# A change to a kernel

A Trainium2 kernel in Tile. Each change is traced through the code before it is run; then its result is given, and at the end why.

## The inputs

From the reference program:

~~~python
kernel_name = 'mk_seq_postln_d4_jaxref_r8_f5fa50'
~~~

The reference program's inputs, by name, type and shape:

~~~text
L0_attn_data: float32 [4, 1024, 128]
L0_attn_W1: float32 [1, 128]
L0_attn_b1: float32 [128]
L0_attn_W2: float32 [256, 128]
L0_ffn_w1: float32 [512, 128]
L0_ffn_b1: float32 [512]
L0_ffn_w2: float32 [128, 512]
L0_ffn_b2: float32 [128]
L1_attn_Wq: float32 [128, 1024]
L1_attn_bq: float32 [1024]
L1_attn_Wk: float32 [128, 1024]
L1_attn_bk: float32 [1024]
L1_attn_Wv: float32 [128, 1024]
L1_attn_bv: float32 [1024]
L1_attn_Wo: float32 [1024, 128]
L1_attn_bo: float32 [128]
L1_ffn_W_fc: float32 [512, 128]
L1_ffn_ln_w: float32 [512]
L1_ffn_ln_b: float32 [512]
L1_ffn_W_proj: float32 [128, 512]
L2_attn_Wq: float32 [128, 128]
L2_attn_Wk: float32 [128, 128]
L2_attn_Wv: float32 [128, 128]
L2_attn_Wo: float32 [128, 128]
L2_attn_Wf1: float32 [128, 8]
L2_attn_Wf2: float32 [8, 128]
L2_attn_Wg1: float32 [128, 8]
L2_attn_Wg2: float32 [8, 128]
L2_attn_norm_weight: float32 [128]
L2_ffn_W1: float32 [4, 128, 512]
L2_ffn_b1: float32 [4, 512]
L2_ffn_W2: float32 [4, 512, 128]
L2_ffn_b2: float32 [4, 128]
L2_ffn_Wu: float32 [128, 1]
L2_ffn_bu: float32 [1]
L3_attn_W_in: float32 [256, 128]
L3_attn_W_dt: float32 [16, 128]
L3_attn_b_dt: float32 [16]
L3_attn_W_B: float32 [1024, 128]
L3_attn_W_C: float32 [1024, 128]
L3_attn_W_out: float32 [128, 128]
L3_attn_A_log: float32 [16]
L3_ffn_W_up: float32 [64, 1024]
L3_ffn_A_up: float32 [64, 64, 32]
L3_ffn_B_up: float32 [64, 64, 32]
L3_ffn_scale_up: float32 [1]
L3_ffn_bias_up: float32 [4096]
L3_ffn_W_down: float32 [64, 4096]
L3_ffn_A_down: float32 [64, 32, 64]
L3_ffn_B_down: float32 [64, 32, 64]
L3_ffn_scale_down: float32 [1]
L3_ffn_bias_down: float32 [1024]
~~~

## The kernel

This version passes the check below. Parts that the changes do not touch are left out, as marked.

~~~python
from contextlib import ExitStack
import numpy as np
import concourse.bass as bass
import concourse.tile as tile
from concourse import mybir
from concourse._compat import with_exitstack
F32 = mybir.dt.float32
I32 = mybir.dt.int32
U32 = mybir.dt.uint32
AF = mybir.ActivationFunctionType
ALU = mybir.AluOpType
AX = mybir.AxisListType
PSUM = bass.MemoryType.PSUM
DRAM = bass.MemoryType.DRAM
P = 128
NB, SEQ, D = 4, 1024, 128
NG = 8
TPG = 4
GT = TPG * P
LN_EPS = 1e-5
WCOLS = 7296
BIG = 3.0e38
class Model:
    def __init__(self, ctx, tc, a, layers):
        self.tc, self.nc, self.a, self.layers = tc, tc.nc, a, layers
        self.n = 0
        self.const = ctx.enter_context(tc.tile_pool(name="const", bufs=1))
        self.wpool = ctx.enter_context(tc.tile_pool(name="weights", bufs=2))
        self.sm = ctx.enter_context(tc.tile_pool(name="small", bufs=4))
        self.ptr = ctx.enter_context(tc.tile_pool(name="ptr", bufs=1, space=PSUM))
        self.dram = ctx.enter_context(tc.tile_pool(name="scratch", bufs=1, space=DRAM))
        self.w = {}
    def t(self, pool, shape, tag, dtype=F32, bufs=None):
        self.n += 1
        return pool.tile(list(shape), dtype, name=f"{tag}_{self.n}", tag=tag, bufs=bufs)
    def load_weights(self, layer):
        nc, a = self.nc, self.a
        slot = self.t(self.wpool, [P, WCOLS], "w")
        at = 0
        out = {}
        queues = [nc.sync, nc.scalar]
        def put(name, src, cols, rows=P, bcast=False, inner=None, start=0):
            nonlocal at
            if start == 0:
                out[name] = slot[:, at : at + cols]
                at += cols
            dst = out[name][start : start + rows]
            if inner:
                dst = dst.rearrange("p (c d) -> p c d", d=inner)
            if bcast:
                src = src.to_broadcast([rows, cols])
            queues[0].dma_start(dst, src)
            queues.reverse()
        if layer == 0:
            put("W1", a["a0_W1"], 1)
            put("b1", a["a0_b1"], 1)
            put("W2", a["a0_W2"].rearrange("(c p) d -> p c d", p=P), 256, inner=D)
        elif layer == 1:
            put("w1T", a["f0_w1T"], 512)
            put("w2T", a["f0_w2T"].rearrange("(c p) d -> p c d", p=P), 512, inner=D)
            put("b1", a["f0_b1"], 4)
            put("b2", a["f0_b2"], D, bcast=True)
        elif layer == 2:
            for n in "qkv":
                put("W" + n, a["a1_W" + n], 1024)
                put("b" + n, a["a1_b" + n], 1024, bcast=True)
            put("Wo", a["a1_Wo"].rearrange("(c p) d -> p c d", p=P), 1024, inner=D)
            put("bo", a["a1_bo"], D, bcast=True)
        elif layer == 3:
            put("fcT", a["f1_fcT"], 512)
            put("prT", a["f1_prT"].rearrange("(c p) d -> p c d", p=P), 512, inner=D)
            put("lnw", a["f1_lnw"], 4)
            put("lnb", a["f1_lnb"], 4)
        elif layer == 4:
            for n in ("Wq", "Wk", "Wv", "Wo"):
                put(n, a["a2_" + n], D)
            put("fg1", a["a2_fg1"], 64)
            put("fg2", a["a2_fg2"], D, rows=64)
            put("nw", a["a2_nw"], 1)
            put("sel", a["c_sel"], 8 * P)
# ... lines 81 to 89 left out
        elif layer == 6:
# ... lines 91 to 98 left out
            put("bd", a["c_bd"], P)
        elif layer == 7:
            put("Wup", a["f3_Wup"], 512)
            put("sup", a["f3_sup"], 1, bcast=True)
            put("sdn", a["f3_sdn"], 1, bcast=True)
            put("bup", a["f3_bup"], 64, rows=64)
            put("bup", a["f3_bup"], 64, rows=64, start=64)
            put("bdn", a["f3_bdn"], 32, rows=32)
            for s in (32, 64, 96):
                put("bdn", a["f3_bdn"], 32, rows=32, start=s)
            put("Wdn", a["f3_Wdn"], 4096, rows=64)
            put("Wdn", a["f3_Wdn"], 4096, rows=64, start=64)
            for n, c in (("ex4", P), ("ex2", P), ("g4", 32), ("g2", 64), ("i32", 1), ("i64", 1), ("m4", 2), ("m2", 2)):
                put(n, a["c_" + n], c)
        assert at <= WCOLS, at
        self.w[layer] = out
    def start(self):
        nc, a = self.nc, self.a
        self.ident = self.t(self.const, [P, P], "ident")
        nc.sync.dma_start(self.ident, a["c_ident"])
        self.ones = self.t(self.const, [P, P], "ones")
        nc.vector.memset(self.ones, 1.0)
        self.neghalf = self.t(self.const, [P, TPG], "neghalf")
        nc.vector.memset(self.neghalf, -0.5)
        self.x = [self.t(self.const, [P, TPG, D], f"x{g}") for g in range(NG)]
        self.xTb = [self.t(self.const, [P, SEQ], f"xT{b}") for b in range(NB)]
        for g in range(NG):
            nc.sync.dma_start(
                self.x[g], a["x"][g * GT : (g + 1) * GT].rearrange("(j p) d -> p j d", p=P)
            )
    def xT(self, g):
        return self.xTb[g // 2][:, (g % 2) * GT : (g % 2) * GT + GT]
    def transpose_group(self, dst, src, copy):
        nc = self.nc
        ps = self.t(self.ptr, [P, GT], "tr")
        for j in range(TPG):
            nc.tensor.transpose(ps[:, j * P : (j + 1) * P], src[:, j, :], self.ident)
        copy(dst, ps)
    def rstd(self, out, var, n, eps):
        nc = self.nc
        v = self.t(self.sm, [P, TPG], "rstd_v")
        nc.gpsimd.tensor_scalar_add(v[:, :n], var, eps)
        nc.gpsimd.tensor_tensor(out, v[:, :n], self.neghalf[:, :n], ALU.pow)
    def stats(self, r, n):
        nc = self.nc
        st = self.t(self.sm, [P, TPG, 6], "ln_st")
        mv = self.t(self.sm, [P, TPG, 2], "ln_mv")
        rs = self.t(self.sm, [P, TPG], "ln_rs")
        for j in range(n):
            nc.vector.bn_stats(st[:, j, :], r[:, j, :])
            nc.vector.bn_aggr(mv[:, j, :], st[:, j, :])
        self.rstd(rs[:, :n], mv[:, :n, 1], n, LN_EPS)
        return mv, rs
    def post_norm(self, g, r, last=False, copy=None):
        nc = self.nc
        mv, rs = self.stats(r, TPG)
        for j in range(TPG):
            nc.vector.tensor_scalar(
                self.x[g][:, j, :], r[:, j, :], mv[:, j, 0:1], rs[:, j : j + 1], ALU.subtract, ALU.mult
            )
        if last:
            nc.sync.dma_start(
                self.a["out"][g * GT : (g + 1) * GT].rearrange("(j p) d -> p j d", p=P), self.x[g]
            )
        else:
            self.transpose_group(self.xT(g), self.x[g], copy or nc.scalar.copy)
    def layer0(self):
        nc, tc, w = self.nc, self.tc, self.w[0]
        W2 = w["W2"].rearrange("p (c d) -> p c d", d=D)
        with ExitStack() as c:
            sb = c.enter_context(tc.tile_pool(name="l0", bufs=2))
            ps_sim = c.enter_context(tc.tile_pool(name="l0sim", bufs=4, space=PSUM))
            ps_o = c.enter_context(tc.tile_pool(name="l0o", bufs=1, space=PSUM))
            for b in range(NB):
# ... lines 173 to 186 left out
                for g in (2 * b, 2 * b + 1):
# ... lines 188 to 219 left out
                    self.post_norm(g, r)
    def softplus(self, z, e):
        nc = self.nc
        nc.scalar.activation(e, z, AF.Abs)
        nc.scalar.activation(e, e, AF.Exp, scale=-1.0)
        nc.scalar.activation(e, e, AF.Ln, bias=1.0)
        nc.vector.scalar_tensor_tensor(z, z, 0.0, e, ALU.max, ALU.add)
    def binarise(self, sb, ps_pool, wT, n, count):
        nc = self.nc
        cols = wT.shape[1] // n
# ... lines 230 to 245 left out
    def layer1(self):
# ... lines 247 to 249 left out
        with ExitStack() as c:
            sb = c.enter_context(tc.tile_pool(name="l1", bufs=2))
            ps_h = c.enter_context(tc.tile_pool(name="l1h", bufs=3, space=PSUM))
            ps_o = c.enter_context(tc.tile_pool(name="l1o", bufs=2, space=PSUM))
            self.binarise(sb, ps_h, w1T, 1, D)
            self.binarise(sb, ps_h, w["w2T"], 4, 512)
            for g in range(NG):
                hT = self.t(sb, [P, 4, GT], "hT")
                for f in range(4):
                    ps = self.t(ps_h, [P, GT], "h")
                    nc.tensor.matmul(ps, lhsT=w1T[:, f * P : (f + 1) * P], rhs=self.xT(g), start=True, stop=True)
                    nc.scalar.activation(hT[:, f, :], ps, AF.Gelu, bias=w["b1"][:, f : f + 1])
                po = self.t(ps_o, [P, TPG, D], "po")
                for j in range(TPG):
                    for f in range(4):
                        nc.tensor.matmul(
                            po[:, j, :], lhsT=hT[:, f, j * P : (j + 1) * P], rhs=w2T[:, f, :], start=(f == 0), stop=(f == 3)
                        )
                r = self.t(sb, [P, TPG, D], "r")
                nc.vector.tensor_tensor(r, po, self.over_tiles(w["b2"]), ALU.add)
                nc.vector.tensor_tensor(r, r, self.x[g], ALU.add)
                self.post_norm(g, r, copy=nc.vector.tensor_copy)
    def over_tiles(self, row):
        return row[:, None, :].to_broadcast([P, TPG, D])
    def layer2(self):
        nc, tc, w = self.nc, self.tc, self.w[2]
        Wo = w["Wo"].rearrange("p (c d) -> p c d", d=D)
        H, C, KB = 16, 64, 2
        with ExitStack() as c:
            cs = c.enter_context(tc.tile_pool(name="l2c", bufs=1))
            io = c.enter_context(tc.tile_pool(name="l2io", bufs=2))
            ev = c.enter_context(tc.tile_pool(name="l2e", bufs=3))
            ps_p = c.enter_context(tc.tile_pool(name="l2p", bufs=2, space=PSUM))
            ps_a = c.enter_context(tc.tile_pool(name="l2a", bufs=1, space=PSUM))
            lo0 = self.t(cs, [P, H, C], "lo0")
            hi0 = self.t(cs, [P, H, C], "hi0")
            for tt, v in ((lo0, -BIG), (hi0, BIG)):
                nc.gpsimd.memset(tt, 0.0)
                nc.gpsimd.memset(tt[:, :, 0:1], v)
            nc.vector.tensor_scalar_mul(w["bq"], w["bq"], 0.125)
            for g in range(NG):
                xb = self.t(io, [P, TPG, D], "xb")
                nc.gpsimd.tensor_tensor(xb, self.x[g], self.over_tiles(w["bo"]), ALU.add)
                r = self.t(io, [P, TPG, D], "r")
                for j in range(TPG):
                    xt = self.xT(g)[:, j * P : (j + 1) * P]
                    q = self.t(io, [P, C, H], "q")
                    v = self.t(io, [P, C, H], "v")
                    k = self.t(io, [P, H, C], "k")
                    for n, dst in (("q", q), ("k", k), ("v", v)):
                        for hb in range(2):
                            ps = self.t(ps_p, [P, 8, C], "pp")
                            cols = slice(hb * 512, (hb + 1) * 512)
                            nc.tensor.matmul(
                                ps.rearrange("p h c -> p (h c)"), lhsT=xt, rhs=w["W" + n][:, cols], start=True, stop=True
                            )
                            bias = w["b" + n][:, cols].rearrange("p (h c) -> p h c", c=C)
                            if n == "k":
                                nc.vector.tensor_tensor(dst[:, hb * 8 : hb * 8 + 8, :], ps, bias, ALU.add)
                            elif n == "q":
                                nc.vector.scalar_tensor_tensor(
                                    dst[:, :, hb * 8 : hb * 8 + 8].rearrange("p c h -> p h c"), ps, 0.125, bias, ALU.mult, ALU.add
                                )
                            else:
                                nc.vector.tensor_tensor(
                                    dst[:, :, hb * 8 : hb * 8 + 8].rearrange("p c h -> p h c"), ps, bias, ALU.add
                                )
                    hi = self.t(io, [P, H, C], "hi", bufs=1)
                    lo = self.t(io, [P, H, C], "lo", bufs=1)
                    m = self.t(io, [P, C, H], "m")
                    kf = k.rearrange("p h c -> p (h c)")
                    nc.vector.tensor_tensor_scan(
                        hi.rearrange("p h c -> p (h c)"), lo0.rearrange("p h c -> p (h c)"), kf, 0.0, ALU.add, ALU.max
                    )
                    nc.vector.tensor_tensor_scan(
                        lo.rearrange("p h c -> p (h c)"), hi0.rearrange("p h c -> p (h c)"), kf, 0.0, ALU.add, ALU.min
                    )
                    hi_c = hi.rearrange("p h c -> p c h")
                    nc.vector.tensor_tensor(m, q, lo.rearrange("p h c -> p c h"), ALU.mult)
                    nc.vector.tensor_tensor(hi_c, q, hi_c, ALU.mult)
                    nc.vector.tensor_tensor(m, m, hi_c, ALU.max)
                    num = self.t(ps_a, [P, 2, 32, H], "num")
                    den = self.t(ps_a, [P, 2, 32, H], "den")
                    kc = k.rearrange("p h c -> p c h")
                    for k0 in range(0, C, KB):
                        nq = C - k0
                        sh = [P, KB, nq, H]
                        e = self.t(ev, [P, KB, C, H], "e")[:, :, :nq, :]
                        o = self.t(ev, [P, KB, C, H], "o")[:, :, :nq, :]
                        nc.vector.tensor_tensor(
                            e,
                            q[:, None, k0:, :].to_broadcast(sh),
                            kc[:, k0 : k0 + KB, None, :].to_broadcast(sh),
                            ALU.mult,
                        )
                        nc.vector.tensor_tensor(e, e, m[:, None, k0:, :].to_broadcast(sh), ALU.subtract)
                        for kk in range(1, KB):
                            nc.vector.memset(e[:, kk, 0:kk, :], 0.0)
                        nc.scalar.activation(e, e, AF.Exp)
                        nc.vector.tensor_tensor(o, e, v[:, k0 : k0 + KB, None, :].to_broadcast(sh), ALU.mult)
                        for kk in range(KB):
                            kq = k0 + kk
                            for dst, src in ((den, e), (num, o)):
                                for hb in range(2):
                                    a0, a1 = max(kq, 32 * hb), 32 * hb + 32
                                    if a0 < a1:
                                        nc.tensor.matmul(
                                            dst[:, hb, a0 - 32 * hb :, :],
                                            lhsT=self.ident,
                                            rhs=src[:, kk, a0 - k0 : a1 - k0, :],
                                            start=(kq == 0),
                                            stop=(kq == a1 - 1),
                                        )
                    ns = self.t(ev, [P, C, H], "o")
                    ds = self.t(ev, [P, C, H], "e")
                    at = self.t(io, [P, H, C], "at", bufs=1)
                    nc.scalar.copy(ds, den.rearrange("p a c h -> p (a c) h"))
                    nc.scalar.copy(ns, num.rearrange("p a c h -> p (a c) h"))
                    nc.vector.reciprocal(ds, ds)
                    nc.vector.tensor_tensor(at.rearrange("p h c -> p c h"), ns, ds, ALU.mult)
                    atf = at.rearrange("p h c -> p (h c)").rearrange("p (c d) -> p c d", d=P)
                    aT = self.t(io, [P, 8, P], "aT", bufs=1)
                    for hb in range(2):
                        ps = self.t(ps_p, [P, 4, P], "pp")
                        for i in range(4):
                            nc.tensor.transpose(ps[:, i, :], atf[:, hb * 4 + i, :], self.ident)
                        nc.scalar.copy(aT[:, hb * 4 : hb * 4 + 4, :], ps)
                    po = self.t(ps_a, [P, D], "po")
                    for i in range(8):
                        nc.tensor.matmul(po, lhsT=aT[:, i, :], rhs=Wo[:, i, :], start=(i == 0), stop=(i == 7))
                    nc.vector.tensor_tensor(r[:, j, :], po, xb[:, j, :], ALU.add)
                self.post_norm(g, r)
    def ternary(self, sb, ps_pool, wT, tag):
        nc = self.nc
        s = self.t(self.sm, [P, 1], "ter_s")
        nc.vector.tensor_reduce(s, wT, AX.X, ALU.add, apply_absolute_value=True)
        pg = self.t(ps_pool, [P, GT], "h")
        nc.tensor.matmul(pg[:, 0:1], lhsT=self.ones, rhs=s, start=True, stop=True)
        hi = self.t(self.sm, [P, 1], "ter_hi")
        lo = self.t(self.sm, [P, 1], "ter_lo")
        nc.vector.tensor_scalar(hi, pg[:, 0:1], 1.0 / 65536, 1e-6, ALU.mult, ALU.add)
        nc.vector.tensor_scalar_mul(lo, hi, -0.5)
        nc.vector.tensor_scalar_mul(hi, hi, 0.5)
        neg = self.t(sb, [P, 512], tag, bufs=1)
        nc.vector.tensor_scalar(neg, wT, lo, None, ALU.is_lt)
        nc.vector.scalar_tensor_tensor(wT, wT, hi, neg, ALU.is_gt, ALU.subtract)
    def layer3(self):
        nc, tc, w = self.nc, self.tc, self.w[3]
        prT = w["prT"].rearrange("p (c d) -> p c d", d=D)
        with ExitStack() as c:
            sb = c.enter_context(tc.tile_pool(name="l3", bufs=2))
            ps_h = c.enter_context(tc.tile_pool(name="l3h", bufs=3, space=PSUM))
            ps_t = c.enter_context(tc.tile_pool(name="l3t", bufs=2, space=PSUM))
            ps_o = c.enter_context(tc.tile_pool(name="l3o", bufs=2, space=PSUM))
# ... lines 404 to 433 left out
    def layer4(self):
        nc, tc, w = self.nc, self.tc, self.w[4]
        sel = w["sel"].rearrange("p (v c) -> p v c", c=P)
        with ExitStack() as c:
            cs = c.enter_context(tc.tile_pool(name="l4c", bufs=1))
            sb = c.enter_context(tc.tile_pool(name="l4", bufs=2))
            ps_a = c.enter_context(tc.tile_pool(name="l4a", bufs=2, space=PSUM))
            ps_v = c.enter_context(tc.tile_pool(name="l4v", bufs=2, space=PSUM))
            ps_o = c.enter_context(tc.tile_pool(name="l4o", bufs=1, space=PSUM))
# ... lines 443 to 498 left out
                    nc.tensor.matmul(po[:, j, :], lhsT=og[:, j * P : (j + 1) * P], rhs=w["Wo"], start=True, stop=True)
# ... lines 500 to 502 left out
    def layer5(self):
# ... lines 504 to 507 left out
        with ExitStack() as c:
            sb = c.enter_context(tc.tile_pool(name="l5", bufs=2))
            ps_h = c.enter_context(tc.tile_pool(name="l5h", bufs=2, space=PSUM))
            ps_y = c.enter_context(tc.tile_pool(name="l5y", bufs=1, space=PSUM))
# ... lines 512 to 565 left out
    def layer6(self):
        nc, tc, w = self.nc, self.tc, self.w[6]
        H, N, HP = 16, 64, 8
        SL, U = w["SL"], w["U"]
        with ExitStack() as c:
            cs = c.enter_context(tc.tile_pool(name="l6c", bufs=1))
            sb = c.enter_context(tc.tile_pool(name="l6", bufs=2))
            ps_p = c.enter_context(tc.tile_pool(name="l6p", bufs=2, space=PSUM))
            ps_g = c.enter_context(tc.tile_pool(name="l6g", bufs=1, space=PSUM))
            ps_s = c.enter_context(tc.tile_pool(name="l6s", bufs=1, space=PSUM))
# ... lines 576 to 579 left out
            for g in range(NG):
                BT = self.t(sb, [P, 8, GT], "BT")
                CT = self.t(sb, [P, 8, GT], "CT")
# ... lines 583 to 598 left out
                A = self.t(sb, [P, TPG, H], "A")
                nc.vector.tensor_tensor(A, dt, negA[:, None, :].to_broadcast([P, TPG, H]), ALU.mult)
                X = self.t(sb, [P, TPG, H, HP], "X")
# ... lines 602 to 715 left out
                self.post_norm(g, r)
    def top2(self, sb, lg, expand, places, n, within, stride, mask):
        nc = self.nc
        l = self.t(sb, [P, 64], "lg")
# ... lines 720 to 730 left out
        sh = [P, n, 4]
# ... lines 732 to 737 left out
        rows = self.t(sb, [P, 64, 2], "rows", dtype=I32)
# ... lines 739 to 742 left out
        sh = [P, n, 2, 2]
# ... lines 744 to 747 left out
    def layer7(self):
# ... lines 749 to 751 left out
        with ExitStack() as c:
            cs = c.enter_context(tc.tile_pool(name="l7c", bufs=1))
            sb = c.enter_context(tc.tile_pool(name="l7", bufs=2))
            gb = c.enter_context(tc.tile_pool(name="l7g", bufs=8))
            ps_l = c.enter_context(tc.tile_pool(name="l7l", bufs=1, space=PSUM))
            ps_t = c.enter_context(tc.tile_pool(name="l7t", bufs=1, space=PSUM))
            ps_h = c.enter_context(tc.tile_pool(name="l7h", bufs=1, space=PSUM))
            ps_u = c.enter_context(tc.tile_pool(name="l7u", bufs=1, space=PSUM))
# ... lines 760 to 765 left out
            for b in range(NB):
# ... lines 767 to 837 left out
                for pq in range(8):
# ... lines 839 to 878 left out
                    )
                nc.sync.dma_start(
                    ys[b].rearrange("(g u) (i j) -> (u i) g j", u=32, j=32), ysb
                )
                for g in (2 * b, 2 * b + 1):
                    yt = self.t(sb, [P, TPG, D], "yt")
                    r = self.t(sb, [P, TPG, D], "r")
                    nc.sync.dma_start(
                        yt, ys[b][(g % 2) * GT : (g % 2) * GT + GT].rearrange("(j p) d -> p j d", p=P)
                    )
                    nc.vector.tensor_tensor(r, self.x[g], yt, ALU.add)
                    self.post_norm(g, r, last=True)
    def run(self):
        self.start()
        layers = list(self.layers)
        self.load_weights(layers[0])
        if layers[0] != 0:
            for g in range(NG):
                self.transpose_group(self.xT(g), self.x[g], self.nc.scalar.copy)
        for i, n in enumerate(layers):
            if i + 1 < len(layers):
                self.load_weights(layers[i + 1])
            getattr(self, f"layer{n}")()
        if layers[-1] != 7:
            for g in range(NG):
                self.nc.sync.dma_start(
                    self.a["out"][g * GT : (g + 1) * GT].rearrange("(j p) d -> p j d", p=P), self.x[g]
                )
@with_exitstack
def tile_model(ctx, tc, a, layers=range(8)):
    Model(ctx, tc, a, layers).run()
def arrays_of(i):
    f = {k: np.asarray(v) for k, v in i.items()}
    c = np.ascontiguousarray
    row = lambda v: c(np.reshape(v, (1, -1)))
    cols = lambda v: c(np.reshape(v, (-1, P)).T)
    a = {
        "x": c(f["L0_attn_data"].reshape(NB * SEQ, D)),
        "a0_W1": cols(f["L0_attn_W1"]),
        "a0_b1": cols(f["L0_attn_b1"]),
        "a0_W2": f["L0_attn_W2"],
        "f0_w1T": c(f["L0_ffn_w1"].T),
        "f0_w2T": c(f["L0_ffn_w2"].T),
        "f0_b1": cols(f["L0_ffn_b1"]),
        "f0_b2": row(f["L0_ffn_b2"]),
        "a1_Wo": f["L1_attn_Wo"],
# ... lines 925 to 935 left out
        "f2_bu": row(f["L2_ffn_bu"]),
        "a3_Wz": c(np.concatenate([f["L3_attn_W_in"].T, f["L3_attn_W_dt"].T], axis=1)),
        "a3_WB": c(f["L3_attn_W_B"].T),
        "a3_WC": c(f["L3_attn_W_C"].T),
        "a3_Wout": c(f["L3_attn_W_out"].T),
        "a3_bdt": row(f["L3_attn_b_dt"]),
        "a3_Alog": row(f["L3_attn_A_log"]),
        "f3_Wup": c(f["L3_ffn_W_up"].reshape(64, 8, D).transpose(2, 1, 0).reshape(D, 512)),
        "f3_Wdn": c(f["L3_ffn_W_down"].reshape(64, 64, 64).transpose(1, 2, 0).reshape(64, 4096)),
        "f3_sup": row(f["L3_ffn_scale_up"]),
        "f3_sdn": row(f["L3_ffn_scale_down"]),
        "f3_bup": c(f["L3_ffn_bias_up"].reshape(64, 64)),
        "f3_bdn": c(f["L3_ffn_bias_down"].reshape(32, 32)),
    }
    for n in "qkv":
        a["a1_W" + n] = f["L1_attn_W" + n]
        a["a1_b" + n] = row(f["L1_attn_b" + n])
    for n in ("Wq", "Wk", "Wv", "Wo"):
        a["a2_" + n] = f["L2_attn_" + n]
    fg1 = np.zeros((D, 64), np.float32)
    fg2 = np.zeros((64, D), np.float32)
    for s, n in ((0, "f"), (32, "g")):
        fg1[:, s : s + 8] = f[f"L2_attn_W{n}1"]
        fg2[s : s + 8] = f[f"L2_attn_W{n}2"]
    a["a2_fg1"], a["a2_fg2"] = fg1, fg2
    for n, s in (("up", "up"), ("dn", "down")):
        both = [f[f"L3_ffn_{m}_{s}"].transpose(0, 2, 1) for m in "AB"]
        t = np.concatenate(both, axis=2)
        a["f3_t" + n] = c(t.reshape(-1, t.shape[2]))
    p, q = np.arange(P)[:, None], np.arange(P)[None, :]
    k = {
        "ident": p == q,
        "SL": p > q,
        "U": p <= q,
        "blk": (p // 8 == q // 8) / 8.0,
        "sel": np.stack([(p // 8 == q // 8) & (q % 8 == v) for v in range(8)], 1).reshape(P, 8 * P) * 8**-0.5,
        "route": np.stack([(e - p[:, 0]) % 4 == n for e in range(4) for n in range(4)], 1),
        "bd": (q // 8) % 2 == p // 64,
        "ex4": p % 4 == q // 32,
        "ex2": p % 2 == q // 64,
        "g4": p // 4 == np.arange(32)[None, :],
        "g2": p // 2 == np.arange(64)[None, :],
        "i32": p % 32,
        "i64": p % 64,
        "m4": (p // 32) % 2 == np.arange(2)[None, :],
        "m2": p // 64 == np.arange(2)[None, :],
    }
    a.update({"c_" + n: c(np.asarray(v, np.float32)) for n, v in k.items()})
    return a
def kernel(**inputs):
# ... lines 986 to 989 left out
    for name, v in arrays_of(inputs).items():
        arrays[f"in_{name}"] = np.ascontiguousarray(v)
        aps[name] = nc.dram_tensor(f"in_{name}", v.shape, mybir.dt.from_np(v.dtype), kind="ExternalInput").ap()
    aps["out"] = nc.dram_tensor("out", (NB * SEQ, D), F32, kind="ExternalOutput").ap()
# ... lines 994 to 998 left out
~~~

## The check

Each version is built for the chip and then run in the instruction-level simulator with its race detector on. The run must end, and the outputs must be finite and agree with the reference within bounds. A version can fail by a data race, a semaphore race, a deadlock, NaN or inf, wrong values, a read of memory that it has not written, or a refusal by the build. The simulator fills memory that was never written with NaN and refuses most reads of bytes that still belong to an earlier tile. Tile gives a tile its slot at its first write; tiles of one tag take their slots in the order in which the code first writes them, while other ready work may be reordered; a deadlock over slots is found when the kernel is built.

## Change 1, to the kernel above

~~~diff
--- before.py
+++ after.py
@@ -18,14 +18,14 @@
 TPG = 4
 GT = TPG * P
 LN_EPS = 1e-5
-WCOLS = 7296
+SLOT = ("a", "b", "a", "b", "c", "d", "c", "d")
+WCOLS = {"a": 7296, "b": 1160, "c": 2872, "d": 5104}
 BIG = 3.0e38
 class Model:
-    def __init__(self, ctx, tc, a, layers):
-        self.tc, self.nc, self.a, self.layers = tc, tc.nc, a, layers
+    def __init__(self, ctx, tc, a):
+        self.tc, self.nc, self.a = tc, tc.nc, a
         self.n = 0
         self.const = ctx.enter_context(tc.tile_pool(name="const", bufs=1))
-        self.wpool = ctx.enter_context(tc.tile_pool(name="weights", bufs=2))
         self.sm = ctx.enter_context(tc.tile_pool(name="small", bufs=4))
         self.ptr = ctx.enter_context(tc.tile_pool(name="ptr", bufs=1, space=PSUM))
         self.dram = ctx.enter_context(tc.tile_pool(name="scratch", bufs=1, space=DRAM))
@@ -35,7 +35,8 @@
         return pool.tile(list(shape), dtype, name=f"{tag}_{self.n}", tag=tag, bufs=bufs)
     def load_weights(self, layer):
         nc, a = self.nc, self.a
-        slot = self.t(self.wpool, [P, WCOLS], "w")
+        kind = SLOT[layer]
+        slot = self.t(self.wpool, [P, WCOLS[kind]], "w" + kind)
         at = 0
         out = {}
         queues = [nc.sync, nc.scalar]
@@ -61,9 +62,10 @@
             put("b1", a["f0_b1"], 4)
             put("b2", a["f0_b2"], D, bcast=True)
         elif layer == 2:
-            for n in "qkv":
-                put("W" + n, a["a1_W" + n], 1024)
-                put("b" + n, a["a1_b" + n], 1024, bcast=True)
+            put("Wq", a["a1_Wq"], 1024)
+            put("bq", a["a1_bq"], 1024, bcast=True)
+            put("Wkv", a["a1_Wkv"], 2048)
+            put("bkv", a["a1_bkv"], 2048, bcast=True)
             put("Wo", a["a1_Wo"].rearrange("(c p) d -> p c d", p=P), 1024, inner=D)
             put("bo", a["a1_bo"], D, bcast=True)
         elif layer == 3:
@@ -110,7 +112,7 @@
             put("Wdn", a["f3_Wdn"], 4096, rows=64, start=64)
             for n, c in (("ex4", P), ("ex2", P), ("g4", 32), ("g2", 64), ("i32", 1), ("i64", 1), ("m4", 2), ("m2", 2)):
                 put(n, a["c_" + n], c)
-        assert at <= WCOLS, at
+        assert at <= WCOLS[kind], at
         self.w[layer] = out
     def start(self):
         nc, a = self.nc, self.a
@@ -118,6 +120,8 @@
         nc.sync.dma_start(self.ident, a["c_ident"])
         self.ones = self.t(self.const, [P, P], "ones")
         nc.vector.memset(self.ones, 1.0)
+        self.rep = self.t(self.const, [P, P], "rep")
+        nc.sync.dma_start(self.rep, a["c_rep"])
         self.neghalf = self.t(self.const, [P, TPG], "neghalf")
         nc.vector.memset(self.neghalf, -0.5)
         self.x = [self.t(self.const, [P, TPG, D], f"x{g}") for g in range(NG)]
@@ -271,114 +275,235 @@
                 self.post_norm(g, r, copy=nc.vector.tensor_copy)
     def over_tiles(self, row):
         return row[:, None, :].to_broadcast([P, TPG, D])
+    def l2_project(self, T):
+        nc, w = self.nc, self.w[2]
+        H, C, R = 16, 64, 4
+        NK = C // R
+        g, j = divmod(T, TPG)
+        xt = self.xT(g)[:, j * P : (j + 1) * P]
+        io, pp = self.l2io, self.l2pp
+        flat = lambda tt: tt.rearrange("p h c -> p (h c)")
+        q = self.t(io, [P, H, C], "q", bufs=1)
+        kv = self.t(io, [P, R, 2, H, NK], "kv", bufs=1)
+        jobs = [("Wq", "bq", hb, flat(q)[:, hb * 512 : (hb + 1) * 512]) for hb in range(2)]
+        jobs += [("Wkv", "bkv", i, kv[:, i].rearrange("p v h n -> p (v h n)")) for i in range(R)]
+        for wn, bn, i, dst in jobs:
+            ps = self.t(pp, [P, 512], "pp")
+            cols = slice(i * 512, (i + 1) * 512)
+            nc.tensor.matmul(ps, lhsT=xt, rhs=w[wn][:, cols], start=True, stop=True)
+            yield
+            if wn == "Wq":
+                nc.vector.scalar_tensor_tensor(dst, ps, 0.125, w[bn][:, cols], ALU.mult, ALU.add)
+            else:
+                nc.vector.tensor_tensor(dst, ps, w[bn][:, cols], ALU.add)
+        k = self.t(io, [P, H, C], "k", bufs=1)
+        nc.scalar.copy(k.rearrange("p h (n r) -> p r h n", r=R), kv[:, :, 0])
+        yield
+        yield
+        hi = self.t(io, [P, H, C], "hi", bufs=1)
+        lo = self.t(io, [P, H, C], "lo", bufs=1)
+        for out, base, op in ((hi, self.lo0, ALU.max), (lo, self.hi0, ALU.min)):
+            nc.vector.tensor_tensor_scan(flat(out), flat(base), flat(k), 0.0, ALU.add, op)
+            yield
+        nc.vector.tensor_tensor(lo, q, lo, ALU.mult)
+        nc.vector.tensor_tensor(hi, q, hi, ALU.mult)
+        nc.vector.tensor_tensor(lo, lo, hi, ALU.max)
+        self.l2tile = (flat(q), kv, flat(lo))
+        yield
+    def l2_spread(self, tile, u, out):
+        nc = self.nc
+        H, C, R, S = 16, 64, 4, 2
+        q, kv, m = tile
+        rep, sel = self.rep, self.rep[:, 0:32]
+        lot = lambda s: slice(32 * (S * u + s), 32 * (S * u + s) + 32)
+        kvr = []
+        for nh in range(2):
+            ps = self.t(self.l2kv, [P, 2, S, H, 8], "kvr")
+            for s in range(S):
+                for i in range(R):
+                    nc.tensor.matmul(
+                        ps[32 * i : 32 * i + 32, :, s],
+                        lhsT=sel[lot(s)],
+                        rhs=kv[lot(s), i, :, :, 8 * nh : 8 * nh + 8],
+                        start=True,
+                        stop=True,
+                    )
+            kvr.append(ps)
+            if nh == 0:
+                qr = self.t(self.l2io, [P, S, H, C], "qr")
+                mr = self.t(self.l2io, [P, S, H, C], "mr")
+                out += [qr, mr, kvr]
+                for dst, src in ((qr, q), (mr, m)):
+                    for s in range(S):
+                        df = dst[:, s].rearrange("p h c -> p (h c)")
+                        for hb in range(2):
+                            ps = self.t(self.l2pp, [P, 512], "pp")
+                            cols = slice(hb * 512, (hb + 1) * 512)
+                            nc.tensor.matmul(ps, lhsT=rep[lot(s)], rhs=src[lot(s), cols], start=True, stop=True)
+                            yield
+                            nc.scalar.copy(df[:, cols], ps)
+        yield
+    def l2_close(self, T, u, acc):
+        nc, w = self.nc, self.w[2]
+        g, j = divmod(T, TPG)
+        io = self.l2io
+        Wo = w["Wo"].rearrange("p (c d) -> p c d", d=D)
+        as_ = self.t(io, [P, 8, P], "as", bufs=1)
+        nc.scalar.copy(as_.rearrange("p c d -> p (c d)"), acc.rearrange("p b h c -> p (b h c)"))
+        yield
+        if u == 0:
+            self.l2aT = self.t(io, [P, 8, P], "aT", bufs=1)
+        aT = self.l2aT
+        for hb in range(2):
+            ps = self.t(self.l2pp, [P, 4, P], "pp")
+            for i in range(4):
+                nc.tensor.transpose(ps[:, i, :], as_[:, 4 * hb + i, :], self.ident)
+            yield
+            rd = self.t(io, [P, 4, 64], "rd")
+            nc.vector.reciprocal(rd, ps[:, :, 0:64])
+            nc.vector.tensor_tensor(
+                aT[:, 4 * hb : 4 * hb + 4, 64 * u : 64 * u + 64], rd, ps[:, :, 64:128], ALU.mult
+            )
+            yield
+        if u == 1:
+            if j == 0:
+                self.l2r = self.t(io, [P, TPG, D], "r", bufs=1)
+            po = self.t(self.l2pp, [P, 512], "pp")[:, :D]
+            for i in range(8):
+                nc.tensor.matmul(po, lhsT=aT[:, i, :], rhs=Wo[:, i, :], start=(i == 0), stop=(i == 7))
+            yield
+            xb = self.t(io, [P, D], "xb")
+            nc.vector.tensor_tensor(xb, self.x[g][:, j, :], w["bo"], ALU.add)
+            nc.vector.tensor_tensor(self.l2r[:, j, :], po, xb, ALU.add)
+            if j == TPG - 1:
+                yield
+                self.post_norm(g, self.l2r)
+        yield
     def layer2(self):
         nc, tc, w = self.nc, self.tc, self.w[2]
-        Wo = w["Wo"].rearrange("p (c d) -> p c d", d=D)
-        H, C, KB = 16, 64, 2
+        H, C, R, S = 16, 64, 4, 2
+        NK = C // R
+        sel = self.rep[:, 0:32]
+        SH = S * H
         with ExitStack() as c:
             cs = c.enter_context(tc.tile_pool(name="l2c", bufs=1))
-            io = c.enter_context(tc.tile_pool(name="l2io", bufs=2))
-            ev = c.enter_context(tc.tile_pool(name="l2e", bufs=3))
-            ps_p = c.enter_context(tc.tile_pool(name="l2p", bufs=2, space=PSUM))
+            self.l2io = c.enter_context(tc.tile_pool(name="l2io", bufs=2))
+            ev = c.enter_context(tc.tile_pool(name="l2e", bufs=2))
+            self.l2pp = c.enter_context(tc.tile_pool(name="l2p", bufs=2, space=PSUM))
+            self.l2kv = c.enter_context(tc.tile_pool(name="l2k", bufs=3, space=PSUM))
             ps_a = c.enter_context(tc.tile_pool(name="l2a", bufs=1, space=PSUM))
-            lo0 = self.t(cs, [P, H, C], "lo0")
-            hi0 = self.t(cs, [P, H, C], "hi0")
-            for tt, v in ((lo0, -BIG), (hi0, BIG)):
+            self.lo0 = self.t(cs, [P, H, C], "lo0")
+            self.hi0 = self.t(cs, [P, H, C], "hi0")
+            for tt, v in ((self.lo0, -BIG), (self.hi0, BIG)):
                 nc.gpsimd.memset(tt, 0.0)
                 nc.gpsimd.memset(tt[:, :, 0:1], v)
             nc.vector.tensor_scalar_mul(w["bq"], w["bq"], 0.125)
-            for g in range(NG):
-                xb = self.t(io, [P, TPG, D], "xb")
-                nc.gpsimd.tensor_tensor(xb, self.x[g], self.over_tiles(w["bo"]), ALU.add)
-                r = self.t(io, [P, TPG, D], "r")
-                for j in range(TPG):
-                    xt = self.xT(g)[:, j * P : (j + 1) * P]
-                    q = self.t(io, [P, C, H], "q")
-                    v = self.t(io, [P, C, H], "v")
-                    k = self.t(io, [P, H, C], "k")
-                    for n, dst in (("q", q), ("k", k), ("v", v)):
-                        for hb in range(2):
-                            ps = self.t(ps_p, [P, 8, C], "pp")
-                            cols = slice(hb * 512, (hb + 1) * 512)
+            c.enter_context(tc.manual_schedule())
+            side = []
+            def run(todo):
+                for _ in todo:
+                    pass
+            def advance():
+                for todo in list(side):
+                    if next(todo, "end") == "end":
+                        side.remove(todo)
+            def finish(todo):
+                if todo in side:
+                    run(todo)
+                    side.remove(todo)
+            order = [("d", 0), *(("n", n) for n in range(8)), ("d", 1), *(("n", n) for n in range(8, NK - 1))]
+            late = []
+            def first(acc, ops, kind, i):
+                qr, mr, kvr = ops
+                f = lambda tt: tt.rearrange("p s h c -> p (s h) c")
+                kk, vv = (kvr[i if kind == "d" else i // 8][:, x].rearrange("p s h n -> p (s h) n") for x in (0, 1))
+                et = self.t(ev, [P, 60 * SH], "e", bufs=5)
+                if kind == "d":
+                    sh = [P, SH, 8, R]
+                    part = lambda tt: f(tt)[:, :, 32 * i : 32 * i + 32].rearrange("p a (n r) -> p a n r", r=R)
+                    kk, vv = (z[:, :, :, None].to_broadcast(sh) for z in (kk, vv))
+                    q0, nq = 32 * i, 32
+                    shape = lambda tt: tt[:, : nq * SH].rearrange("p (a n r) -> p a n r", n=8, r=R)
+                else:
+                    q0 = R * (i + 1)
+                    nq = C - q0
+                    sh = [P, SH, nq]
+                    part = lambda tt: f(tt)[:, :, q0:]
+                    kk, vv = (z[:, :, i % 8, None].to_broadcast(sh) for z in (kk, vv))
+                    shape = lambda tt: tt[:, : nq * SH].rearrange("p (a q) -> p a q", q=nq)
+                e = shape(et)
+                nc.vector.tensor_tensor(e, part(qr), kk, ALU.mult)
+                (nc.gpsimd if kind == "n" else nc.vector).tensor_tensor(e, e, part(mr), ALU.subtract)
+                if kind == "d":
+                    nc.vector.memset(e[64:128, :, :, 0:2], -BIG)
+                    nc.vector.memset(e[32:64, :, :, 0], -BIG)
+                    nc.vector.memset(e[96:128, :, :, 2], -BIG)
+                flat = et[:, : nq * SH]
+                nc.scalar.activation(flat, flat, AF.Exp)
+                late.append((acc, et, shape, vv, q0, nq, (kind, i)))
+            def second():
+                acc, et, shape, vv, q0, nq, what = late.pop(0)
+                ot = self.t(ev, [P, 60 * SH], "o")
+                nc.vector.tensor_tensor(shape(ot), shape(et), vv, ALU.mult)
+                for hb in range(2):
+                    for d, src in ((0, et), (1, ot)):
+                        rows = src[:, : nq * SH].rearrange("p (s h q) -> p s h q", s=S, q=nq)
+                        for s in range(S):
+                            at = 32 * (S * d + s)
                             nc.tensor.matmul(
-                                ps.rearrange("p h c -> p (h c)"), lhsT=xt, rhs=w["W" + n][:, cols], start=True, stop=True
+                                acc[at : at + 32, hb, :, q0 : q0 + nq],
+                                lhsT=sel,
+                                rhs=rows[:, s, 8 * hb : 8 * hb + 8, :],
+                                start=(what == order[0]),
+                                stop=(what == order[-1]),
                             )
-                            bias = w["b" + n][:, cols].rearrange("p (h c) -> p h c", c=C)
-                            if n == "k":
-                                nc.vector.tensor_tensor(dst[:, hb * 8 : hb * 8 + 8, :], ps, bias, ALU.add)
-                            elif n == "q":
-                                nc.vector.scalar_tensor_tensor(
-                                    dst[:, :, hb * 8 : hb * 8 + 8].rearrange("p c h -> p h c"), ps, 0.125, bias, ALU.mult, ALU.add
-                                )
-                            else:
-                                nc.vector.tensor_tensor(
-                                    dst[:, :, hb * 8 : hb * 8 + 8].rearrange("p c h -> p h c"), ps, bias, ALU.add
-                                )
-                    hi = self.t(io, [P, H, C], "hi", bufs=1)
-                    lo = self.t(io, [P, H, C], "lo", bufs=1)
-                    m = self.t(io, [P, C, H], "m")
-                    kf = k.rearrange("p h c -> p (h c)")
-                    nc.vector.tensor_tensor_scan(
-                        hi.rearrange("p h c -> p (h c)"), lo0.rearrange("p h c -> p (h c)"), kf, 0.0, ALU.add, ALU.max
-                    )
-                    nc.vector.tensor_tensor_scan(
-                        lo.rearrange("p h c -> p (h c)"), hi0.rearrange("p h c -> p (h c)"), kf, 0.0, ALU.add, ALU.min
-                    )
-                    hi_c = hi.rearrange("p h c -> p c h")
-                    nc.vector.tensor_tensor(m, q, lo.rearrange("p h c -> p c h"), ALU.mult)
-                    nc.vector.tensor_tensor(hi_c, q, hi_c, ALU.mult)
-                    nc.vector.tensor_tensor(m, m, hi_c, ALU.max)
-                    num = self.t(ps_a, [P, 2, 32, H], "num")
-                    den = self.t(ps_a, [P, 2, 32, H], "den")
-                    kc = k.rearrange("p h c -> p c h")
-                    for k0 in range(0, C, KB):
-                        nq = C - k0
-                        sh = [P, KB, nq, H]
-                        e = self.t(ev, [P, KB, C, H], "e")[:, :, :nq, :]
-                        o = self.t(ev, [P, KB, C, H], "o")[:, :, :nq, :]
-                        nc.vector.tensor_tensor(
-                            e,
-                            q[:, None, k0:, :].to_broadcast(sh),
-                            kc[:, k0 : k0 + KB, None, :].to_broadcast(sh),
-                            ALU.mult,
-                        )
-                        nc.vector.tensor_tensor(e, e, m[:, None, k0:, :].to_broadcast(sh), ALU.subtract)
-                        for kk in range(1, KB):
-                            nc.vector.memset(e[:, kk, 0:kk, :], 0.0)
-                        nc.scalar.activation(e, e, AF.Exp)
-                        nc.vector.tensor_tensor(o, e, v[:, k0 : k0 + KB, None, :].to_broadcast(sh), ALU.mult)
-                        for kk in range(KB):
-                            kq = k0 + kk
-                            for dst, src in ((den, e), (num, o)):
-                                for hb in range(2):
-                                    a0, a1 = max(kq, 32 * hb), 32 * hb + 32
-                                    if a0 < a1:
-                                        nc.tensor.matmul(
-                                            dst[:, hb, a0 - 32 * hb :, :],
-                                            lhsT=self.ident,
-                                            rhs=src[:, kk, a0 - k0 : a1 - k0, :],
-                                            start=(kq == 0),
-                                            stop=(kq == a1 - 1),
-                                        )
-                    ns = self.t(ev, [P, C, H], "o")
-                    ds = self.t(ev, [P, C, H], "e")
-                    at = self.t(io, [P, H, C], "at", bufs=1)
-                    nc.scalar.copy(ds, den.rearrange("p a c h -> p (a c) h"))
-                    nc.scalar.copy(ns, num.rearrange("p a c h -> p (a c) h"))
-                    nc.vector.reciprocal(ds, ds)
-                    nc.vector.tensor_tensor(at.rearrange("p h c -> p c h"), ns, ds, ALU.mult)
-                    atf = at.rearrange("p h c -> p (h c)").rearrange("p (c d) -> p c d", d=P)
-                    aT = self.t(io, [P, 8, P], "aT", bufs=1)
-                    for hb in range(2):
-                        ps = self.t(ps_p, [P, 4, P], "pp")
-                        for i in range(4):
-                            nc.tensor.transpose(ps[:, i, :], atf[:, hb * 4 + i, :], self.ident)
-                        nc.scalar.copy(aT[:, hb * 4 : hb * 4 + 4, :], ps)
-                    po = self.t(ps_a, [P, D], "po")
-                    for i in range(8):
-                        nc.tensor.matmul(po, lhsT=aT[:, i, :], rhs=Wo[:, i, :], start=(i == 0), stop=(i == 7))
-                    nc.vector.tensor_tensor(r[:, j, :], po, xb[:, j, :], ALU.add)
-                self.post_norm(g, r)
+                if what == order[-1]:
+                    return acc
+            units = [(T, u) for T in range(NG * TPG) for u in range(2)]
+            run(self.l2_project(0))
+            tile = self.l2tile
+            ops = []
+            run(self.l2_spread(tile, 0, ops))
+            closing = None
+            for n, (T, u) in enumerate(units):
+                acc = self.t(ps_a, [P, 2, 8, C], "acc")
+                following = []
+                if u == 0:
+                    spread = self.l2_spread(tile, 1, following)
+                    project = None
+                elif T + 1 < NG * TPG:
+                    project = self.l2_project(T + 1)
+                    spread = None
+                else:
+                    project = spread = None
+                for todo in (project, spread):
+                    if todo:
+                        side.append(todo)
+                for what in order:
+                    first(acc, ops, *what)
+                    if len(late) > 2:
+                        done = second()
+                        if done is not None:
+                            side.append(self.l2_close(*units[n - 1], done))
+                    advance()
+                    if project and project not in side and not spread and u == 1:
+                        tile = self.l2tile
+                        spread = self.l2_spread(tile, 0, following)
+                        side.append(spread)
+                if project:
+                    finish(project)
+                    if not spread:
+                        tile = self.l2tile
+                        spread = self.l2_spread(tile, 0, following)
+                        side.append(spread)
+                if spread:
+                    finish(spread)
+                ops = following
+            while late:
+                done = second()
+            side.append(self.l2_close(*units[-1], done))
+            while side:
+                advance()
     def ternary(self, sb, ps_pool, wT, tag):
         nc = self.nc
         s = self.t(self.sm, [P, 1], "ter_s")
@@ -890,23 +1015,17 @@
                     self.post_norm(g, r, last=True)
     def run(self):
         self.start()
-        layers = list(self.layers)
-        self.load_weights(layers[0])
-        if layers[0] != 0:
-            for g in range(NG):
-                self.transpose_group(self.xT(g), self.x[g], self.nc.scalar.copy)
-        for i, n in enumerate(layers):
-            if i + 1 < len(layers):
-                self.load_weights(layers[i + 1])
-            getattr(self, f"layer{n}")()
-        if layers[-1] != 7:
-            for g in range(NG):
-                self.nc.sync.dma_start(
-                    self.a["out"][g * GT : (g + 1) * GT].rearrange("(j p) d -> p j d", p=P), self.x[g]
-                )
+        for half in (range(4), range(4, 8)):
+            with self.tc.tile_pool(name=f"weights{half[0]}", bufs=1) as self.wpool:
+                for n in half:
+                    if n == half[0]:
+                        self.load_weights(n)
+                    if n + 1 in half:
+                        self.load_weights(n + 1)
+                    getattr(self, f"layer{n}")()
 @with_exitstack
-def tile_model(ctx, tc, a, layers=range(8)):
-    Model(ctx, tc, a, layers).run()
+def tile_model(ctx, tc, a):
+    Model(ctx, tc, a).run()
 def arrays_of(i):
     f = {k: np.asarray(v) for k, v in i.items()}
     c = np.ascontiguousarray
@@ -947,9 +1066,10 @@
         "f3_bup": c(f["L3_ffn_bias_up"].reshape(64, 64)),
         "f3_bdn": c(f["L3_ffn_bias_down"].reshape(32, 32)),
     }
-    for n in "qkv":
-        a["a1_W" + n] = f["L1_attn_W" + n]
-        a["a1_b" + n] = row(f["L1_attn_b" + n])
+    for n in "Wb":
+        a[f"a1_{n}q"] = c(f[f"L1_attn_{n}q"].reshape(-1, 1024))
+        kv = np.stack([f[f"L1_attn_{n}{m}"].reshape(-1, 16, 16, 4).transpose(0, 3, 1, 2) for m in "kv"], 2)
+        a[f"a1_{n}kv"] = c(kv.reshape(-1, 2048))
     for n in ("Wq", "Wk", "Wv", "Wo"):
         a["a2_" + n] = f["L2_attn_" + n]
     fg1 = np.zeros((D, 64), np.float32)
@@ -965,6 +1085,7 @@
     p, q = np.arange(P)[:, None], np.arange(P)[None, :]
     k = {
         "ident": p == q,
+        "rep": p % 32 == q % 32,
         "SL": p > q,
         "U": p <= q,
         "blk": (p // 8 == q // 8) / 8.0,
~~~

### Trace

1. Hunks in order.
- `SLOT`/`WCOLS`: four weight tags `wa`..`wd` of 7296, 1160, 2872 and 5104 columns; the `wpool` with bufs=2 is gone.
- `load_weights`: slot per kind; layer 2 loads `Wq`, `bq`, `Wkv`, `bkv`.
- `start`: new const `rep` [128,128].
- `l2_project`, `l2_spread`, `l2_close`: generators over `l2io` (q, kv, k, hi, lo, qr, mr, as, aT, rd, r, xb), PSUM `pp` and `kvr`.
- `layer2`: pools `l2e` (e×5, o×2), `l2p` 2, `l2k` 3, `acc`; `manual_schedule`; `first`/`second` lagged by two.
- `run`: one weights pool with bufs=1 per half.
- `arrays_of`: interleaved kv layout, `c_rep`.

2. Weights. Layer 2: 1024+1024+2048+2048+1024+128 = 7296, equal to `a`. Layer 1: 512+512+4+128 = 1156; layer 3: 1032; both are within 1160. Layer 7: 512+2+64+32+4096+128+128+32+64+1+1+2+2 = 5064, within 5104. The lines for layers 4 to 6 are partly left out. `load_weights(2)` is traced before `layer1()` into tag `wa`, whose slot layer 0 frees; `load_weights(3)` needs `wb`, freed by layer 1. Both holders are traced earlier, so no cycle forms. The removed transposes ran only when `layers[0] != 0`, and the removed store only when the last layer was not 7.

3. PSUM banks in layer 2: `tr` 1, `pp` 2, `kvr` 3 (2·2·16·8·4 = 2048 bytes each), `acc` 2·8·64·4 = 4096 bytes, 2 banks. The total is 8 of 8.

4. SBUF bytes per partition in layer 2.
- const: 3×512 + 32 + 16384 + 16384 = 34336.
- small: 4×(32+96+32+32) = 768, plus `ter_*` 384; tags of this pool in left-out lines are not counted.
- weights0: 29184 + 4640 = 33824.
- l2c: 8192.
- l2io: q 4096, kv 8192, k, hi, lo 12288, qr 16384, mr 16384, as 4096, aT 4096, rd 2048, r 2048, xb 1024 = 70656.
- l2e: 7×7680 = 53760.

The sum is 201920. The Trainium skill ("SBUF — State Buffer") gives about 208 KiB usable, which leaves about 10,900, less the tags not counted.

5. Matmul operands in `l2_spread`. For u=0, `lot` gives rows 0:32 and 32:64; for u=1, 64:96 and 96:128. `lhsT` and `rhs` both use `lot(s)`, and outputs start at `32 * i`. Each `rhs` carries 2·16·8 = 256 columns, and `ps[.., :, s]` is [32, 2, 16, 8]. `sel[lot(s)]` is a 32×32 identity, so partition 32i+t receives key residue i of token t. The qr/mr matmuls each get their own `pp` tile.

6. Do two row tiles write one bank? The lines are:
`ps = self.t(self.l2kv, [P, 2, S, H, 8], "kvr")`, then `for s in range(S): for i in range(R): nc.tensor.matmul(ps[32 * i : 32 * i + 32, :, s], lhsT=sel[lot(s)], ...)`.
For T=0, u=0, nh=0 TensorE issues eight matmuls:
- s=0: row tile 0, quadrants 0, 1, 2, 3, fp32 columns 0:128 and 256:384.
- s=1: row tile 32, quadrants 0, 1, 2, 3, columns 128:256 and 384:512.

All eight write the single 2 KiB bank of `ps`. Matmul 5 (s=1, i=0) writes the same bank and quadrant as matmul 1 from another row tile. No `yield`, reader or other instruction stands between them. The Trainium skill ("PSUM — Partial Sum Buffer") states that different row tiles may not access one bank at the same time, that software must synchronise them, and that this raised the collision error when measured at four or more columns. Tile gives two TensorE writes queue order only. The Trainium skill ("TensorE: Matmul & The Clock Gate") states that matmuls start and end in program order but that tiles overlap, starting about 4 ns apart. Matmul 5 can thus start while 256-column matmuls of row tile 0 are still writing. Disjoint columns do not help, and no printed line adds a wait. This is an unordered bank conflict. It is first traced at `run(self.l2_spread(tile, 0, ops))` and repeats for both nh in all 64 units.

7. Written-bits in `kvr`: each matmul has start and stop set. The s=1 start clears the bits of s=0 but keeps its data, and nothing accumulates afterwards.

8. `acc` accumulation. `at` takes 0, 32, 64, 96, so each (hb, d, s) owns one bank × quadrant. `lhsT=sel` spans 128 rows, so one row tile is used. ("d",0) starts on q 0:32. ("n",0) covers q 4:64, adding on 4:32 and overwriting 32:64 where bits are clear. ("d",1) then adds on 32:64. Is any key counted twice? ("n",i) covers q ≥ 4(i+1), while the diagonal covers the queries of the key's own block. Block 15 comes from ("d",1) alone, which matches `range(8, NK - 1)`.

9. Masks. Residue i must be masked for r < i. Partitions 32:64 mask r=0, 64:128 mask r=0,1, and 96:128 also mask r=2. Exp of -BIG gives 0, and residue 0 always survives, so the denominator is positive. `e` is sized 60·32: nq is at most 60. The GpSimd subtract reads `e` and `mr`, both in SBUF. `first` and `second` read one PSUM operand each.

10. Can the slots deadlock? `order` has 17 entries. A `second` follows each `first` once three are pending.
- `kvr`: A, B (current) and C (next nh=0) fill the three slots. D waits for A, whose last reader is `second` of ("n",7), issued at index 10. For u=0, the spread yields eight times (advances 0 to 7) and writes D at advance 8. TensorE then holds D's matmuls, waiting on VectorE multiplies for indices 7 and 8, traced at indices 9 and 10. Those need `o` slots, freed by TensorE matmuls of `second` for indices 5 and 6, traced at indices 7 and 8, before advance 8. The chain clears. For u=1, the project takes 12 advances, so D comes later.
- `acc` (bufs=1): `l2_close` is appended at index 1 and its copy runs in that advance. The new `acc` is first written at index 2.
- q, kv, lo (bufs=1): their last readers are in the spread, finished before the next project begins.
- aT: written at u=0 of T+1, after the `po` matmuls of T were traced in the earlier close.

How `manual_schedule` treats these waits is not printed.

11. `l2_close`: transposed columns 0:64 are denominators (d=0, s=0,1) and 64:128 numerators. Chunk c holds heads 2c and 2c+1, matching `Wo`. `post_norm(g)` runs after both units of tile j=3, and project T+1 reads another group's `xT` by then. `l2r` has all four j written before it is read.

12. Weighing. Space, bits, masks and slots close on printed lines. Step 6 does not close: two row tiles write one bank back to back on every schedule, at the first spread of layer 2. A refusal or deadlock tied to `manual_schedule` stays possible but rests on unseen builder behaviour, so it ranks lower. The forecast is a PSUM bank conflict on `kvr`.

Verdict before the run: it fails with a data race (chance of passing: 24 in 100).

### Result

The version failed with a data race.

~~~text
PsumBankConflict: PSUM bank conflict (core 0): PE WRITE(kvr_414_1534) and the earlier PE WRITE(kvr_414_1534) both use PSUM bank 3, partitions 0-31, and nothing orders them: the earlier instruction is PE instruction #460 and engine PE is only synchronized with PE instructions through #459. PSUM collision: two Tensor Engine matmuls from different row tiles (stationary operands at SBUF partitions 0 and 32, tiling mode 32x32) write the same PSUM bank quadrant (partitions 0-31 and 0-31) without ordering. The PE array runs different row tiles of one tiling mode concurrently; on trn2 this is NRT error 1004 (PSUM_COLLISION) at 4 or more fp32 columns per matmul and silently wrong sums at 1-2 columns.
Prior Instruction I-1535 :  PE Matmult out=[dt.float32@kvr_414_1534_set:[[512, 32], [256, 2], [1, 128]]] in=[dt.float32@kv_404_1506_set:[[2048, 32], [16, 32], [1, 8]], dt.float32@rep_3_70_set:[[128, 32], [1, 32]]] start_tensor_calc=True stop_tensor_calc=True tile_size=(32, 32) tile_position=(0, 0) 
Current Instruction I-1539 :  PE Matmult out=[dt.float32@kvr_414_1534_set+128:[[512, 32], [256, 2], [1, 128]]] in=[dt.float32@kv_404_1506_set+65536:[[2048, 32], [16, 32], [1, 8]], dt.float32@rep_3_70_set+4096:[[128, 32], [1, 32]]] start_tensor_calc=True stop_tensor_calc=True tile_size=(32, 32) tile_position=(32, 0) 
~~~

## Trying a fix

Step 6 found this: I-1535 and I-1539, tile positions (0, 0) and (32, 0), are its matmuls 1 and 5 into `kvr_414_1534`, bank 3, partitions 0-31. The `kvr` matmuls need one row tile; selecting tokens through a 128-row stationary supplies it without another bank.

~~~diff
--- before.py
+++ after.py
@@ -315,5 +315,5 @@
         H, C, R, S = 16, 64, 4, 2
         q, kv, m = tile
-        rep, sel = self.rep, self.rep[:, 0:32]
+        rep = self.rep
         lot = lambda s: slice(32 * (S * u + s), 32 * (S * u + s) + 32)
         kvr = []
@@ -324,6 +324,6 @@
                     nc.tensor.matmul(
                         ps[32 * i : 32 * i + 32, :, s],
-                        lhsT=sel[lot(s)],
-                        rhs=kv[lot(s), i, :, :, 8 * nh : 8 * nh + 8],
+                        lhsT=self.ident[:, lot(s)],
+                        rhs=kv[:, i, :, :, 8 * nh : 8 * nh + 8],
                         start=True,
                         stop=True,
~~~

`self.ident[:, lot(s)]` picks the same 32 tokens from 128 finite rows, so values stay the same and every `kvr` matmul uses all rows. Outputs still fill one bank, and tile counts, traced order and space do not change. The `qr` and `mr` matmuls keep separate `pp` tiles, whose reuse waits for a copy. The build already succeeded. A later fault in the lagged schedule or in the left-out layers may have been hidden. Chance of passing: 80 in 100.

The patched version stopped with an error in the simulator.

~~~text
RuntimeError: I-1629: start=False matmul into acc_426_1578 accumulates into some of its elements and overwrites others (their has_written bits differ): an earlier matmul of the group wrote a different footprint
~~~

### A second try, on top of the first

The first fault is gone, and one that it hid now shows: the `kvr` bank conflict is not reported, and the run reaches `acc_426_1578`. Likely I-1629 is the first `acc` matmul of `("n", 0)`. The started `("d", 0)` matmuls set only columns 0:32 of each head. `("n", 0)` has `q0 = 4` and `nq = 60`, so its matmul with start=False adds on 4:32 and overwrites 32:64. The change's `order` and `start=(what == order[0])` bring this about. Every later entry lies inside columns already written. A repair has to set all 64 columns before any narrower addition. A zero stationary over 512 finite weight columns does so in each `hb` bank, with no straddling range and no new order of the tiles. Splitting `("n", 0)` at 32 would also separate the cases, but its upper part would still rely on clear bits.

~~~diff
--- before.py
+++ after.py
@@ -395,4 +395,6 @@
             self.lo0 = self.t(cs, [P, H, C], "lo0")
             self.hi0 = self.t(cs, [P, H, C], "hi0")
+            zero = self.t(cs, [P, P], "zero")
+            nc.vector.memset(zero, 0.0)
             for tt, v in ((self.lo0, -BIG), (self.hi0, BIG)):
                 nc.gpsimd.memset(tt, 0.0)
@@ -444,4 +446,13 @@
             def second():
                 acc, et, shape, vv, q0, nq, what = late.pop(0)
+                if what == order[0]:
+                    for hb in range(2):
+                        nc.tensor.matmul(
+                            acc[:, hb].rearrange("p h c -> p (h c)"),
+                            lhsT=zero,
+                            rhs=w["Wkv"][:, 0:512],
+                            start=True,
+                            stop=False,
+                        )
                 ot = self.t(ev, [P, 60 * SH], "o")
                 nc.vector.tensor_tensor(shape(ot), shape(et), vv, ALU.mult)
@@ -455,5 +466,5 @@
                                 lhsT=sel,
                                 rhs=rows[:, s, 8 * hb : 8 * hb + 8, :],
-                                start=(what == order[0]),
+                                start=False,
                                 stop=(what == order[-1]),
                             )
~~~

Each opening matmul writes 512 zeros per partition in one bank, all four quadrants, so every later `acc` matmul finds all its bits set and adds. The `zero` tile takes 512 of the bytes left by step 4. The first write of `acc` moves only a few lines earlier and still waits for the same copy. The risk is a later fault in values or in `l2_close`, which this stop may hide. Chance of passing: 79 in 100.

The patched version passed the check.

The patched version passed, so both messages are gone; it was not run on a chip. One row tile now writes each `kvr` bank, which cures the conflict. The second patch gives every `acc` addition set bits, at the price of two more matmuls per unit, 128 in all. "A repair has to set all 64 columns" is too strong: cutting `("n", 0)` at 32 also leaves no mixed matmul, though that was not run.

## Why change 1 failed

Two rules decide the runs. The Trainium skill ("PSUM — Partial Sum Buffer") says that software must keep different row tiles from using one bank at the same time. The original kernel's `acc`-like sums used `lhsT=self.ident` over all 128 rows, and its projections did too with `lhsT=xt`, so all of these stayed in one row tile.

The second rule is the simulator's: a matmul with start=False, issued as in this kernel, may not add to some of its elements and overwrite others. The original loop wrote all columns of each half at `kq == 0` and narrowed afterwards, so it never mixed the two.

The two faults differ on a chip. The same page reports error 1004 for the row-tile conflict at four or more columns per matmul. For the second it says that the chip adds or overwrites element by element, by bits kept per quadrant and column. The mix in step 8 would therefore have given the intended sums there. By that rule only the first patch removes a fault that a chip would meet; the second satisfies the simulator's check and leaves the sums the same.

The trace in hindsight. Step 6 decided the first run, naming both the matmuls and the rule. Step 8 saw that `("n", 0)` adds on 4:32 and overwrites 32:64, and read the chip's behaviour rightly, but did not foresee that the simulator refuses such a mix. Steps 2 and 4 rested partly on left-out lines, and step 10 left `manual_schedule` open. That the failing version was built and reached the simulator settles the space sums and the refusal or build-time slot deadlock held open in step 12. The patched version passed, so the masks, the key coverage and the closing arithmetic of steps 8, 9 and 11 hold in its outputs.

To carry over. When matmuls slice `lhsT` and `rhs` at different 32-partition starts, list which of them write the same PSUM bank and quadrant: queue order and disjoint columns do not separate row tiles of one tiling mode. For the simulator, check also for each start=False matmul that its elements are either all written before in the group or all not; the chip decides this element by element.
